# Placement of the projection and finish work relative to the attention units in the static event order

A Trainium2 kernel in raw Bass, reviewed for correctness before it was run.

## The reference

~~~python
import numpy as np
import jax
import jax.numpy as jnp
def _softmax(x, axis=-1):
    return jax.nn.softmax(x, axis=axis)
def _gelu(x):
    return jax.nn.gelu(x, approximate=True)
def _silu(x):
    return jax.nn.silu(x)
def _sigmoid(x):
    return jax.nn.sigmoid(x)
def _layernorm(x, axis=-1, eps=1e-05):
    m = jnp.mean(x, axis=axis, keepdims=True)
    v = jnp.var(x, axis=axis, keepdims=True)
    return (x - m) / jnp.sqrt(v + eps)
def _scatter_add(tgt, idx, src, axis=0):
    return tgt.at[idx].add(src)
def _segment_sum(src, seg, n):
    return jax.ops.segment_sum(src, seg, n)
kernel_name = 'mk_cond_resid_d2_seqx_r2_710a6b'
def setup_inputs(seed: int=0):
    np.random.seed(seed)
    _w = jnp.asarray
    def _rec_inputs():
        import jax
        import jax.numpy as jnp
        _rk = jax.random.key(seed)
        x = -0.0002919 + 1 * jax.random.normal(jax.random.fold_in(_rk, 1), (8, 512, 512), jnp.float32)
        _lenS = 512 - jax.random.randint(jax.random.fold_in(_rk, 7), (8,), 0, max(1, 512 // 4) + 1, jnp.int32)
        _lenS2 = 512 - jax.random.randint(jax.random.fold_in(_rk, 8), (8,), 0, max(1, 512 // 4) + 1, jnp.int32)
        cond_1024 = 0.0061147 + 1.02565 * jax.random.normal(jax.random.fold_in(_rk, 11), (8, 512), jnp.float32)
        _validS = jnp.arange(512)[None, :] < _lenS[:, None]
        _validS2 = jnp.arange(512)[None, :] < _lenS2[:, None]
        _causal = jnp.tril(jnp.ones((512, 512), dtype=bool))
        mask_Bx1x1xS_ff0 = jnp.where(jnp.ones((8, 1, 1, 512), dtype=bool), 0.0, -1000000000.0).astype(jnp.float32)
        return (x, cond_1024, mask_Bx1x1xS_ff0)
    x, cond_1024, mask_Bx1x1xS_ff0 = _rec_inputs()
    def _L0_cond_setup():
        import jax, jax.numpy as jnp
        import numpy as np
        EMBED = 512
        HEADS = 16
        HDIM = EMBED // HEADS
        MASK_OUT = -10000.0
        def _split_heads(t):
            B, T, _ = t.shape
            return t.reshape(B, T, HEADS, HDIM).transpose(0, 2, 1, 3)
        key = jax.random.key(seed)
        ks = jax.random.split(key, 12)
        B, S = (4, 1023)
        scale = 0.02
        return {'word_hidden_states': jax.random.normal(ks[0], (B, S, EMBED), jnp.float32), 'image_hidden_states': jax.random.normal(ks[1], (B, EMBED), jnp.float32), 'attention_mask': jnp.zeros((B, 1, 1, S), jnp.float32), 'c_attn_w': jax.random.normal(ks[2], (EMBED, 3 * EMBED), jnp.float32) * scale, 'c_attn_b': jnp.zeros((3 * EMBED,), jnp.float32), 'c_proj_w': jax.random.normal(ks[3], (EMBED, EMBED), jnp.float32) * scale, 'c_proj_b': jnp.zeros((EMBED,), jnp.float32), 'uk_w': jax.random.normal(ks[4], (EMBED, EMBED), jnp.float32) * scale, 'uk_b': jnp.zeros((EMBED,), jnp.float32), 'uv_w': jax.random.normal(ks[5], (EMBED, EMBED), jnp.float32) * scale, 'uv_b': jnp.zeros((EMBED,), jnp.float32)}
    _L0_cond_all = _L0_cond_setup()
    _L0_cond_in = {k: v for k, v in _L0_cond_all.items() if k in ('c_attn_w', 'c_attn_b', 'c_proj_w', 'c_proj_b', 'uk_w', 'uk_b', 'uv_w', 'uv_b')}
    del _L0_cond_all
    def _L1_cond_setup():
        import jax, jax.numpy as jnp
        import numpy as np
        N, T, D, H = (64, 256, 512, 512)
        key = jax.random.key(seed)
        k1, k2, k3, k4 = jax.random.split(key, 4)
        x = jax.random.normal(k1, (N, T, D), dtype=jnp.float32)
        h0 = jax.random.normal(k2, (N, H), dtype=jnp.float32)
        Wx = jax.random.normal(k3, (D, H), dtype=jnp.float32) / np.sqrt(D)
        Wh = jax.random.normal(k4, (H, H), dtype=jnp.float32) / np.sqrt(H)
        b = jnp.zeros((H,), dtype=jnp.float32)
        return {'x': x, 'h0': h0, 'Wx': Wx, 'Wh': Wh, 'b': b}
    _L1_cond_all = _L1_cond_setup()
    _L1_cond_in = {k: v for k, v in _L1_cond_all.items() if k in ('Wx', 'Wh', 'b')}
    del _L1_cond_all
    return {'x': x, 'cond_1024': cond_1024, 'mask_Bx1x1xS_ff0': mask_Bx1x1xS_ff0, 'L0_cond_c_attn_w': _L0_cond_in['c_attn_w'], 'L0_cond_c_attn_b': _L0_cond_in['c_attn_b'], 'L0_cond_c_proj_w': _L0_cond_in['c_proj_w'], 'L0_cond_c_proj_b': _L0_cond_in['c_proj_b'], 'L0_cond_uk_w': _L0_cond_in['uk_w'], 'L0_cond_uk_b': _L0_cond_in['uk_b'], 'L0_cond_uv_w': _L0_cond_in['uv_w'], 'L0_cond_uv_b': _L0_cond_in['uv_b'], 'L1_cond_Wx': _L1_cond_in['Wx'], 'L1_cond_Wh': _L1_cond_in['Wh'], 'L1_cond_b': _L1_cond_in['b']}
def reference(x, cond_1024, mask_Bx1x1xS_ff0, L0_cond_c_attn_w, L0_cond_c_attn_b, L0_cond_c_proj_w, L0_cond_c_proj_b, L0_cond_uk_w, L0_cond_uk_b, L0_cond_uv_w, L0_cond_uv_b, L1_cond_Wx, L1_cond_Wh, L1_cond_b):
    import jax
    import jax.numpy as jnp
    def _L0_cond_ref(word_hidden_states, image_hidden_states, attention_mask, c_attn_w, c_attn_b, c_proj_w, c_proj_b, uk_w, uk_b, uv_w, uv_b):
        import jax, jax.numpy as jnp
        import numpy as np
        EMBED = 512
        HEADS = 16
        HDIM = EMBED // HEADS
        MASK_OUT = -10000.0
        def _split_heads(t):
            B, T, _ = t.shape
            return t.reshape(B, T, HEADS, HDIM).transpose(0, 2, 1, 3)
        B, S, _ = word_hidden_states.shape
        qkv = word_hidden_states @ c_attn_w + c_attn_b
        q_word, k_word, v_word = jnp.split(qkv, 3, axis=-1)
        img = image_hidden_states[:, None, :]
        k_img = img @ uk_w.T + uk_b
        v_img = img @ uv_w.T + uv_b
        k = jnp.concatenate([k_img, k_word], axis=1)
        v = jnp.concatenate([v_img, v_word], axis=1)
        q = _split_heads(q_word)
        k = _split_heads(k)
        v = _split_heads(v)
        scores = jnp.einsum('bhqd,bhkd->bhqk', q, k) / jnp.sqrt(jnp.float32(HDIM))
        qi = jnp.arange(S)[:, None]
        kj = jnp.arange(S + 1)[None, :]
        causal = kj <= qi + 1
        scores = jnp.where(causal[None, None], scores, jnp.float32(MASK_OUT))
        zero_col = jnp.zeros(attention_mask.shape[:-1] + (1,), attention_mask.dtype)
        mask = jnp.concatenate([zero_col, attention_mask], axis=-1)
        scores = scores + mask
        attn = jax.nn.softmax(scores, axis=-1)
        out = jnp.einsum('bhqk,bhkd->bhqd', attn, v)
        out = out.transpose(0, 2, 1, 3).reshape(B, S, EMBED)
        out = out @ c_proj_w + c_proj_b
        return out
    def _L1_cond_ref(x, h0, Wx, Wh, b):
        import jax, jax.numpy as jnp
        import numpy as np
        N, T, D, H = (64, 256, 512, 512)
        xw = jnp.einsum('ntd,dh->nth', x, Wx) + b
        def step(prev_h, xw_t):
            next_h = jnp.tanh(prev_h @ Wh + xw_t)
            return (next_h, next_h)
        _, hs = jax.lax.scan(step, h0, jnp.swapaxes(xw, 0, 1))
        return jnp.swapaxes(hs, 0, 1)
    x = x + _L0_cond_ref(x, cond_1024, mask_Bx1x1xS_ff0, L0_cond_c_attn_w, L0_cond_c_attn_b, L0_cond_c_proj_w, L0_cond_c_proj_b, L0_cond_uk_w, L0_cond_uk_b, L0_cond_uv_w, L0_cond_uv_b)
    x = x + _L1_cond_ref(x, cond_1024, L1_cond_Wx, L1_cond_Wh, L1_cond_b)
    return x
_drawn_inputs = setup_inputs
def setup_inputs(seed=0):
    import zlib
    import numpy as np
    out = dict(_drawn_inputs(seed))
    spreads = {'L0_cond_c_attn_b': (0.0, 0.1),
     'L0_cond_c_proj_b': (0.0, 0.1),
     'L0_cond_uk_b': (0.0, 2.0),
     'L0_cond_uv_b': (0.0, 0.8),
     'L1_cond_b': (0.0, 0.1)}
    factors = {'L0_cond_uk_w': 8.0, 'L0_cond_uv_w': 7.353}
    for name, (base, spread) in spreads.items():
        noise = np.random.default_rng([zlib.crc32(name.encode()), seed]).standard_normal(out[name].shape)
        drawn = base * np.exp(spread * noise) if base else spread * noise
        out[name] = jnp.asarray(drawn.astype(out[name].dtype))
    for name, factor in factors.items():
        out[name] = (out[name] * factor).astype(out[name].dtype)
    return out
~~~

## The kernel before

This version passed the check below.

Parts that the change does not touch are left out, as marked.

~~~python
from contextlib import ExitStack
import concourse.bass as bass
from concourse import mybir
P = 128
Q = 32
B = 8
S = 512
D = 512
H = 16
DH = D // H
C = D // P
HC = H // C
BLOCKS = S // P
PAIRS = B // 2
TRIPS = BLOCKS * PAIRS
UNITS = 2 * H
HEADS = TRIPS * UNITS
GROUPS = HEADS // HC
STEPS = S // (BLOCKS * PAIRS)
HALF = STEPS // 2
OUTS = S // HALF
SCALE = DH ** -0.5
ROOT = DH ** 0.5
BANK = 512
PROBS = 4
TURNED = 6
TILES = 2
VTILES = 3
TURN_LAG = 4
PV_LAG = 10
F32 = mybir.dt.float32
F32R = mybir.dt.float32r
ALU = mybir.AluOpType
ACT = mybir.ActivationFunctionType
AX = mybir.AxisListType
WEIGHT_LOADS = 16 * 2
SETUP_LOADS = 16 * 11
DENSE_KINDS = ("q", "k", "v", "imgscore", "imgturn", "rowturn", "proj", "wx", "x1n", "out")
def block_of(g):
    return g // PAIRS
def main_order():
    out = []
    def project(g):
        return ([("xsplit", g, k, 0.0) for k in range(2)]
                + [e for c in (0, 1) for e in (("q", g, c, 1.4), ("k", g, c, 1.4), ("imgscore", g, c, 0.5))]
                + [("v", g, i, 1.4) for i in range(4)] + [("vstore", g, 0, 0.0)]
                + [e for c in (2, 3) for e in (("q", g, c, 1.4), ("k", g, c, 1.4), ("imgscore", g, c, 0.5))])
    def finish(g):
        last = "keep" if block_of(g) == BLOCKS - 1 else "wx"
        return ([("proj", g, c, 1.4) for c in range(C)] + [("xload", g + 2, 0, 0.0)] * (g + 2 < TRIPS)
                + [("x1n", g, e, 0.85) for e in range(2)]
                + [(last, g, c, 1.7 * (last == "wx")) for c in range(C)] + [("finished", g, 0, 0.0)])
    out += [("xload", 0, 0, 0.0), ("xload", 1, 0, 0.0), ("mskload", 0, 0, 0.0), ("mskload", 0, 1, 0.0),
            ("vimgload", 0, 0, 0.0), ("vimgload", 0, 1, 0.0)] + project(0)
    side, loads = [], [("kqload", group, 0, 0.0) for group in range(TILES)]
    loads += [("vload", group, 0, 0.0) for group in range(VTILES)]
    def flush():
        ready = {(kind, g, i) for kind, g, i, _ in out[-200:]}
        for load in list(loads):
            trip, c = load[1] // 8, load[1] % C
            after = ("k", trip, c) if load[0] == "kqload" else ("vstore", trip, 0)
            if after in ready or load[1] % 8 > C:
                out.append(load)
                loads.remove(load)
    for u in range(HEADS + 2 * H):
        g, h = divmod(u, UNITS)
        if h == 0 and g < TRIPS:
            out += side
            flush()
            side = project(g + 1) if g + 1 < TRIPS else []
        if h == 10 and g:
            side = finish(g - 1) + side
        block, h2 = divmod(u, H)
        if h2 == 8 and 0 < block <= 2 * TRIPS:
            out.append(("norm", block - 1, 0, 0.9))
            if block + 1 < 2 * TRIPS:
                out.append(("vimgload", (block + 1) // 2, (block + 1) % 2, 0.0))
        if h2 == 9 and 0 < block <= 2 * TRIPS:
            out.append(("attnlow", block - 1, 0, 0.0))
        p = block_of(min(g, TRIPS - 1))
        if u >= PV_LAG and (u - PV_LAG) % HC == 0 and u - PV_LAG < HEADS:
            v = u - PV_LAG
            out.append(("pv", v // HC, 0, 0.05 + 0.213 * (block_of(v // UNITS) + 1)))
            if v // HC + VTILES < GROUPS:
                loads.append(("vload", v // HC + VTILES, 0, 0.0))
        if TURN_LAG <= u < HEADS + TURN_LAG:
            v = u - TURN_LAG
            out.append(("turn", v, 0, 0.11 * (block_of(v // UNITS) + 1)))
        if u < HEADS:
            out.append(("score", u, 0, max(0.11, 0.053 * (p + 1)) + 0.06))
            if u % HC == HC - 1 and u // HC + TILES < GROUPS:
                loads.append(("kqload", u // HC + TILES, 0, 0.0))
            if h2 == 15 and block + 2 < 2 * TRIPS:
                out.append(("mskload", (block + 2) // 2, block % 2, 0.0))
        if 0 < block <= 2 * TRIPS:
            out += {1: [("imgprob", block - 1, 0, 0.0)], 2: [("total", block - 1, 0, 0.0)],
                    4: [("imgturn", block - 1, 0, 0.15)], 5: [("rowturn", block - 1, 0, 0.45)]}.get(h2, [])
        if g < TRIPS:
            room = UNITS - 1 - h
            take = len(side) if room == 0 else -(-len(side) // (room + 1))
            if h < 10 and g:
                take = 0
            out += side[:take]
            side = side[take:]
        else:
            out += side
            side = []
        flush()
    return out
def order():
    main = main_order()
    ends = {g: n for n, (kind, g, _, _) in enumerate(main) if kind == "finished"}
    begins = {}
    for n, (kind, g, _, _) in enumerate(main):
        if kind in ("wx", "keep"):
            begins.setdefault(g, n)
    place = {}
    for group in range((BLOCKS - 1) * PAIRS):
        first, last = ends[group + PAIRS - 1] + 1, begins[group + PAIRS]
        whole = sum(w for *_, w in main[first:last])
        done, n = 0.0, 0
        for at in range(first, last):
            done += main[at][3]
            while n < STEPS and done >= whole * (n + 0.5) / STEPS:
                place.setdefault(at, []).append(group * STEPS + n)
                n += 1
        assert n == STEPS
    events, late = [], []
    def step(t):
        nonlocal late
        events.extend(late)
        events.append(("step", t, 0))
        late = [("pre", t, 0), ("tanh", t, 0)]
        if t % HALF == 1 and t > HALF:
            late += [("out", t // HALF - 1, 0)]
    for at, (kind, g, i, _) in enumerate(main):
        if kind in ("wx", "keep"):
            events.extend(late)
            late = []
        events.append((kind, g, i))
        if len(late) and kind in ("score", "turn", "q", "k", "v", "proj", "pv", "wx", "x1n", "keep"):
            events.extend(late)
            late = []
        for t in place.get(at, []):
            step(t)
    events.append(("tail", 0, 0))
    for t in range((BLOCKS - 1) * P, S):
        step(t)
    events.extend(late)
    events.append(("out", OUTS - 1, 0))
    return events
def attention_recurrence(nc, x, cond, mask, w_qkv, b_qk, b_v, w_proj, b_proj, uk_w, uk_b, uv_w, uv_b,
                         w_x, w_h, b_h, ident_in, causal_in, headmask_in, out):
    ORDER = order()
    JOB = {}
    for kind, g, i in ORDER:
        if kind in DENSE_KINDS:
            JOB[kind, g, i] = len(JOB)
    with ExitStack() as ctx:
        def sb(name, shape, dt=F32):
            return ctx.enter_context(nc.sbuf_tensor(name, shape, dt))
        def sem(name):
            return ctx.enter_context(nc.semaphore(name))
        wqkv_hi = sb("wqkv_hi", [P, C, 3 * D], F32R)
        wqkv_lo = sb("wqkv_lo", [P, C, 3 * D], F32R)
        wproj_hi = sb("wproj_hi", [P, C, D], F32R)
        wproj_lo = sb("wproj_lo", [P, C, D], F32R)
        wx = sb("wx", [P, C, D])
        wh = sb("wh", [P, C, D])
        bqk = sb("bqk", [P, 2, C])
        bv = sb("bv", [P, D])
        bproj = sb("bproj", [P, C])
        bx = sb("bx", [P, C])
        ukb = sb("ukb", [P, C])
        ident = sb("ident", [P, P])
        causal = sb("causal", [P, P])
        xin = sb("xin", [P, 2, C, 2 * P])
        xT_hi = sb("xT_hi", [P, C, 2 * P], F32R)
        xT_lo = sb("xT_lo", [P, C, 2 * P], F32R)
        qs_hi = sb("qs_hi", [P, 2, 2 * P], F32R)
        qs_lo = sb("qs_lo", [P, 2, 2 * P], F32R)
        ks_hi = sb("ks_hi", [P, 2, 2 * P], F32R)
        ks_lo = sb("ks_lo", [P, 2, 2 * P], F32R)
        kq_tiles = sb("kq", [P, TILES, HC * (P + S)], F32R)
        vbuf = sb("vbuf", [P, 2 * D + VTILES * BLOCKS * P])
        msk = sb("msk", [P, 2, S])
        kimg = sb("kimg", [P, C, B, HC])
        kimgx = sb("kimgx", [P, C, B, 2 * HC], F32R)
        vimg = sb("vimg", [H, 2, D])
        probs = sb("probs", [P, PROBS, S])
        probsT = sb("probsT", [P, TURNED, S])
        nmax = sb("nmax", [P, 2, H])
        nimg = sb("nimg", [P, 2, 2, H])
        rowsum = sb("rowsum", [P, 2, H])
        dimg = sb("dimg", [P, 2, H])
        pimg = sb("pimg", [P, 2, H])
        total = sb("total", [P, 2, H])
        rinv = sb("rinv", [P, 2, H])
        pimgT = sb("pimgT", [H, P])
        attnT_hi = sb("attnT_hi", [P, C, 2 * P], F32R)
        attnT_lo = sb("attnT_lo", [P, C, 2 * P], F32R)
        x1T = sb("x1T", [P, C, 2 * P])
        x1nat = sb("x1nat", [P, 2, D])
        xw = sb("xw", [P, PAIRS, PAIRS, C, 2, STEPS])
        pre = sb("pre", [P, C, Q])
        hist = sb("hist", [P, 2, C, B, HALF])
        x1out = sb("x1out", [P, D])
        imgT = sb("imgT", [P, C, B])
        dense = [ctx.enter_context(nc.psum_tensor(f"dense{i}", [P, BANK], F32)) for i in range(2)]
        scores = [ctx.enter_context(nc.psum_tensor(f"scores{i}", [P, BANK], F32)) for i in range(2)]
        turned = [ctx.enter_context(nc.psum_tensor(f"turned{i}", [P, BANK], F32)) for i in range(2)]
        pv = ctx.enter_context(nc.psum_tensor("pv", [P, BANK], F32))
        rec = ctx.enter_context(nc.psum_tensor("rec", [P, BANK], F32))
        vnew = vbuf[:, 0:2 * D].rearrange("p (e d) -> p e d", e=2)
        vtile = [vbuf[:, 2 * D + n * BLOCKS * P:2 * D + (n + 1) * BLOCKS * P].rearrange("p (n d) -> p n d", d=P)
                 for n in range(VTILES)]
        rinvx = x1nat[:, 0, :].rearrange("p (h q) -> p h q", h=H)
        rbc = x1nat[:, 1, :].rearrange("p (c q) -> p c q", c=C)
        spare = probsT[:].rearrange("p a n -> p (a n)")
        uk_raw = spare[:, 0:C * D].rearrange("p (o d) -> p o d", o=C)
        uv_raw = vbuf[:, 0:C * D].rearrange("p (o d) -> p o d", o=C)
        headmask = spare[:, C * D:(C + 1) * D]
        vimg_all = spare[:, (C + 1) * D:(C + 2) * D]
        raw_proj = [spare[:, D * c:D * c + D] for c in range(C)]
        vimg_heads = x1nat[:, 0, :]
        cond_sb = x1out[0:B, :]
        image_w = [wx, wh]
        xw_flat = xw[:].rearrange("p a b c e t -> p (a b c e t)")
        W2 = 3 * D // 2
        raw_qkv = [xw_flat[:, W2 * i:W2 * (i + 1)] for i in range(5)]
        raw_qkv += [probs[:].rearrange("p a n -> p (a n)")[:, 0:W2], x1T[:].rearrange("p f t -> p (f t)")[:, 0:W2],
                    msk[:].rearrange("p e n -> p (e n)")[:, 0:W2]]
        imgTx = rbc.rearrange("p f (b h) -> p f b h", b=B)
        pre_all = pre[:].rearrange("p f q -> p (f q)")
        x1kept = xw[:].rearrange("p a b f e t -> p a b (f e t)").rearrange(
            "p a b (k f e t) -> p a b k f e t", k=2, f=C, e=2)
        x1step = vbuf[:, 0:2 * C * B * HALF].rearrange("p (k f b t) -> p k f b t", k=2, f=C, b=B)
        kq_dram = nc.dram_tensor("kq_dram", [3, PAIRS, P, C, 2, P + S], F32, kind="Internal").ap()
        v_dram = nc.dram_tensor("v_dram", [B, S, D], F32, kind="Internal").ap()
        vimg_dram = nc.dram_tensor("vimg_dram", [B, H, D], F32, kind="Internal").ap()
        x1_dram = nc.dram_tensor("x1_dram", [B, S, D], F32, kind="Internal").ap()
        weights_loaded = sem("weights_loaded")
        qkv_loaded = [sem(f"qkv_loaded{i}") for i in range(2 * C)]
        proj_loaded = sem("proj_loaded")
        bv_loaded = sem("bv_loaded")
        high_ready = sem("high_ready")
        low_ready = sem("low_ready")
        setup_loaded = sem("setup_loaded")
        setup_turned = sem("setup_turned")
        setup_copied = sem("setup_copied")
        setup_product = sem("setup_product")
        zeroed = sem("zeroed")
        image_ready = sem("image_ready")
        kimg_ready = sem("kimg_ready")
        x_loaded = [[sem(f"x_loaded{i}_{k}") for k in range(2)] for i in range(2)]
        msk_loaded = [sem(f"msk_loaded{e}") for e in range(2)]
        vimg_loaded = [sem(f"vimg_loaded{e}") for e in range(2)]
        vimg_stored = sem("vimg_stored")
        mask_scaled = sem("mask_scaled")
        mask_ready = sem("mask_ready")
        q_high = sem("q_high")
        k_high = sem("k_high")
        q_stored = [sem(f"q_stored{i}") for i in range(2)]
        k_stored = [sem(f"k_stored{i}") for i in range(2)]
        tile_loaded = [sem(f"tile_loaded{i}") for i in range(TILES)]
        v_stored = sem("v_stored")
        v_loaded = [sem(f"v_loaded{i}") for i in range(VTILES)]
        dense_ready = sem("dense_ready")
        dense_copied = [sem(f"dense_copied{i}") for i in range(2)]
        scores_ready = sem("scores_ready")
        shifted_ready = sem("shifted_ready")
        probs_ready = sem("probs_ready")
        turned_ready = sem("turned_ready")
        turned_copied = [sem(f"turned_copied{i}") for i in range(2)]
        pv_done = sem("pv_done")
        dimg_ready = sem("dimg_ready")
        pimg_ready = sem("pimg_ready")
        total_ready = sem("total_ready")
        recip_ready = sem("recip_ready")
        rinv_ready = sem("rinv_ready")
        attn_summed = sem("attn_summed")
        attn_ready = sem("attn_ready")
        attn_high = sem("attn_high")
        attn_split = sem("attn_split")
        xT_high = sem("xT_high")
        xT_low = sem("xT_low")
        x1_kept = sem("x1_kept")
        x1_set_out = sem("x1_set_out")
        x1_stored = sem("x1_stored")
        x1out_loaded = sem("x1out_loaded")
        rec_ready = sem("rec_ready")
        rec_turned = sem("rec_turned")
        pre_ready = sem("pre_ready")
        h_ready = sem("h_ready")
        out_stored = sem("out_stored")
        def folded(ap):
            return ap.rearrange("p (j f c) -> p f j c", j=C, f=C)
        def bank(kind, g, i):
            return dense[JOB[kind, g, i] % 2]
        def copied(kind, g, i):
            return dense_copied[JOB[kind, g, i] % 2]
        def wait_bank(eng, kind, g, i):
            n = JOB[kind, g, i]
            if n > 1:
# ... lines 305 to 313 left out
        def rec_bank(t):
            return scores[0] if t >= (BLOCKS - 1) * P and t % 2 == 0 else rec
        def split_product(out, hi, lo, moving_hi, moving_lo, first, last):
            pe = nc.tensor
# ... lines 318 to 324 left out
        def _(sp):
# ... lines 326 to 336 left out
            for kind, g, i in ORDER:
# ... lines 338 to 345 left out
                elif kind == "mskload":
                    if g == 0:
                        sp.wait_ge(low_ready, 2 * C)
                    else:
                        sp.wait_ge(shifted_ready, UNITS * (g - 1) + H * (i + 1))
                    sp.dma_start(msk[:, i, 0:P * (p + 1)], mask[2 * r + i, 0, 0:1, 0:P * (p + 1)]
                                 .broadcast_to([P, P * (p + 1)])).then_inc(msk_loaded[i], 16)
                elif kind == "vimgload":
                    if g == 0:
                        sp.wait_ge(vimg_stored, 16)
                    else:
                        sp.wait_ge(attn_summed, 2 * (g - 1) + i + 1)
                    sp.dma_start(vimg[:, i, :], vimg_dram[2 * r + i, :, :]).then_inc(vimg_loaded[i], 16)
                elif kind in ("q", "k"):
                    wait_copied(sp, kind, g, i)
                    if kind == "q":
                        parts, at, stored = (qs_hi, qs_hi, qs_lo), 0, q_stored
                    else:
                        parts, at, stored = (ks_hi, ks_lo, ks_hi), P * (p + 1), k_stored
                    for part, src in enumerate(parts):
# ... lines 366 to 391 left out
        def _(pool):
# ... lines 393 to 404 left out
            for kind, g, i in ORDER:
# ... lines 406 to 426 left out
                elif kind == "x1n":
                    wait_copied(pool, "x1n", g, i)
                    pool.dma_start(x1_dram[2 * r + i, P * p:P * p + P, :], x1nat[:, i, :]).then_inc(x1_stored, 16)
                elif kind == "finished" and g == PAIRS - 1:
                    load_x1(0)
                elif kind == "out":
# ... lines 433 to 441 left out
        def _(act):
# ... lines 443 to 450 left out
            for kind, g, i in ORDER:
# ... lines 452 to 457 left out
                elif kind in ("q", "k"):
                    wait_dense(act, kind, g, i)
                    n = 2 * g + i // 2
                    if kind == "q":
                        hi, t, stored, high = qs_hi, 0, q_stored, q_high
                        if g or i > 1:
                            wait_dense(act, "imgscore", *((g, i - 2) if i > 1 else (g - 1, i + 2)))
                    else:
                        hi, t, stored, high = ks_hi, 1, k_stored, k_high
                    if n:
# ... lines 468 to 470 left out
                elif kind == "score":
                    trip, u = divmod(g, UNITS)
                    n = P * (block_of(trip) + 1)
                    e, h = divmod(u, H)
                    act.wait_ge(shifted_ready, g + 1)
                    act.activation(probs[:, g % PROBS, 0:n], probs[:, g % PROBS, 0:n], ACT.Exp, scale=-1.0,
                                   bias=nmax[:, e, h:h + 1], accum_out=rowsum[:, e, h:h + 1]).then_inc(probs_ready, 1)
                elif kind == "turn" and g % 2:
                    n = P * (block_of(g // UNITS) + 1)
                    act.wait_ge(turned_ready, g + 1)
                    if g >= TURNED:
# ... lines 482 to 499 left out
                elif kind == "wx":
                    wait_dense(act, kind, g, i)
                    if i == 0 and g >= PAIRS:
                        act.wait_ge(pre_ready, STEPS * (g - PAIRS + 1))
                    cells = xw[:, r, :, i] if p % 2 == 0 else xw[:, :, r, i]
                    act.activation(cells.rearrange("p g e t -> p g e t"),
                                   bank(kind, g, i)[:, 0:2 * P].rearrange("p (e g t) -> p g e t", e=2, g=PAIRS),
# ... lines 507 to 512 left out
                elif kind == "tanh":
                    act.wait_ge(pre_ready, g + 1)
                    if g % HALF == 0 and g >= 2 * HALF:
                        wait_dense(act, "out", g // HALF - 2, 0)
                    act.activation(hist[:, g // HALF % 2, :, :, g % HALF], pre[:, :, 0:B], ACT.Tanh).then_inc(h_ready, 1)
        @block.vector
        def _(dve):
# ... lines 520 to 567 left out
            for kind, g, i in ORDER:
# ... lines 569 to 574 left out
                elif kind in ("q", "k"):
                    high, hi, lo, t = (q_high, qs_hi, qs_lo, 0) if kind == "q" else (k_high, ks_hi, ks_lo, 1)
                    dve.wait_ge(high, C * g + i + 1)
                    dve.scalar_tensor_tensor(out=lo[:, i % 2, :], in0=bank(kind, g, i)[:, 0:2 * P],
# ... lines 579 to 595 left out
                elif kind == "score":
                    trip, u = divmod(g, UNITS)
                    n = P * (block_of(trip) + 1)
                    e, h = divmod(u, H)
# ... lines 600 to 606 left out
                    dve.tensor_tensor_reduce(out=probs[:, g % PROBS, 0:n], in0=scores[g % 2][:, 0:n],
                                             in1=msk[:, e, 0:n], scale=-SCALE, scalar=nimg[:, trip % 2, e, h:h + 1],
                                             op0=ALU.add, op1=ALU.min, accum_out=nmax[:, e, h:h + 1]
                                             ).then_inc(shifted_ready, 1)
                elif kind == "turn" and g % 2 == 0:
                    n = P * (block_of(g // UNITS) + 1)
                    dve.wait_ge(turned_ready, g + 1)
                    if g >= TURNED:
# ... lines 615 to 633 left out
                elif kind == "norm":
                    dve.wait_ge(attn_summed, g + 1)
                    wait_copied(dve, "rowturn", g, 0)
                    if g > 1 and g % 2 == 0:
                        trip = g // 2 - 1
                        if block_of(trip) == BLOCKS - 1:
                            wait_dense(dve, "x1n", trip, 1)
                            dve.wait_ge(x1_kept, C * (trip - (BLOCKS - 1) * PAIRS + 1))
                        else:
                            wait_dense(dve, "wx", trip, C - 1)
                    for mine in halves(g % 2):
# ... lines 645 to 657 left out
                elif kind == "pre":
# ... lines 659 to 663 left out
                    elif g % P == 0:
                        for c in (C - 2, C - 1):
                            wait_copied(dve, "wx", b * PAIRS + PAIRS - 1, c)
                    if b == BLOCKS - 1 and s == 0:
                        set_out(r, 0)
                    dve.wait_ge(rec_ready, g + 1)
                    dve.transpose(pre_all, rec_bank(g)[:, 0:P]).then_inc(rec_turned, 1)
                    dve.wait_ge(rec_turned, g + 1)
                    if b == BLOCKS - 1:
                        dve.tensor_tensor(pre[:, :, 0:B], pre[:, :, 0:B],
                                          bx[:].unsqueeze(2).broadcast_to([P, C, B]), ALU.add).then_inc(pre_ready, 1)
                        if s == 0:
                            set_out(r, 1)
                    else:
                        cells = xw[:, :, r, :, :, s] if b % 2 == 0 else xw[:, r, :, :, :, s]
                        sums = pre[:, :, 0:B].rearrange("p f (b e) -> p f b e", e=2)
                        dve.tensor_tensor(sums, sums, cells.rearrange("p a f e -> p f a e"), ALU.add).then_inc(pre_ready, 1)
# ... lines 681 to 687 left out
        def _(pe):
# ... lines 689 to 715 left out
            for kind, g, i in ORDER:
# ... lines 717 to 719 left out
                if kind in ("q", "k"):
# ... lines 721 to 723 left out
                    for f in range(C):
                        if kind == "q" and i == 0 and f % 2 == 0:
                            pe.wait_ge(xT_low, 2 * g + f // 2 + 1)
                        last = split_product(d[:, 0:2 * P], wqkv_hi[:, f, w0:w0 + P], wqkv_lo[:, f, w0:w0 + P],
# ... lines 728 to 747 left out
                elif kind == "score":
                    trip, u = divmod(g, UNITS)
                    n = P * (block_of(trip) + 1)
                    group, j = divmod(g, HC)
# ... lines 752 to 757 left out
                elif kind == "turn":
                    p = block_of(g // UNITS)
                    pe.wait_ge(probs_ready, g + 1)
                    if g > 1:
# ... lines 762 to 765 left out
                elif kind == "pv":
# ... lines 767 to 770 left out
                    pe.wait_ge(v_loaded[g % VTILES], 16 * (g // VTILES + 1))
                    if c == 0 and g:
                        pe.wait_ge(attn_ready, 2 * (g // C))
                    for k in range(p + 1):
                        for j in range(HC):
                            last = pe.matmul(pv[Q * j:Q * j + Q, P * c:P * c + P],
                                             vtile[g % VTILES][:, k, Q * j:Q * j + Q],
                                             probsT[:, (HC * g + j) % TURNED, P * k:P * k + P],
                                             start=c == 0 and k == 0, stop=False, skip_group_check=True)
                    last.then_inc(pv_done, 1)
                elif kind == "imgturn":
# ... lines 782 to 796 left out
                elif kind == "proj":
                    if g == 0 and i == 0:
                        pe.wait_ge(low_ready, 3 * C)
                    if i == 0:
# ... lines 801 to 820 left out
                elif kind == "step":
# ... lines 822 to 837 left out
                    for f in range(C):
                        for j in range(C):
                            last = pe.matmul(d[Q * j:Q * j + B, 0:P], hist[:, before // HALF, f, :, before % HALF],
                                             wh[:, f, P * j:P * j + P], start=f == 0 and not tail, stop=f == C - 1)
                    last.then_inc(rec_ready, 1)
                elif kind == "out":
# ... lines 844 to 848 left out
def kernel(x, cond_1024, mask_Bx1x1xS_ff0, L0_cond_c_attn_w, L0_cond_c_attn_b, L0_cond_c_proj_w,
# ... lines 850 to 883 left out
    aps = {name: nc.dram_tensor(name, a.shape, mybir.dt.from_np(a.dtype), kind="ExternalInput").ap()
           for name, a in arrays.items()}
    out = nc.dram_tensor("out", (B, S, D), F32, kind="ExternalOutput").ap()
# ... lines 887 to 889 left out
~~~

## The change

The event order interleaves per-head attention units with side work: projecting the next trip's q, k and v, and finishing the previous trip (output projection, x1 transpose, recurrent input). Instead of spreading that side work a few events at a time over the units of a trip, this version emits all of it in one run after the trip's last unit. The attention units of a trip then form an uninterrupted stretch, the dense matmuls run back to back, and the slot arithmetic in `main_order` goes away.

~~~diff
--- before.py
+++ after.py
@@ -95,14 +95,11 @@
         if 0 < block <= 2 * TRIPS:
             out += {1: [("imgprob", block - 1, 0, 0.0)], 2: [("total", block - 1, 0, 0.0)],
                     4: [("imgturn", block - 1, 0, 0.15)], 5: [("rowturn", block - 1, 0, 0.45)]}.get(h2, [])
         if g < TRIPS:
-            room = UNITS - 1 - h
-            take = len(side) if room == 0 else -(-len(side) // (room + 1))
-            if h < 10 and g:
-                take = 0
-            out += side[:take]
-            side = side[take:]
+            if h == UNITS - 1:
+                out += side
+                side = []
         else:
             out += side
             side = []
         flush()
~~~

## The check

The check is the build for the chip, then a run in the instruction-level simulator with its race detector on. The run must end, and the outputs must be finite and agree with the reference within bounds. The ways it can end:

A. it passes
B. a data race: two accesses to the same memory (SBUF, PSUM or DRAM) that nothing orders, a PSUM bank conflict among them
C. a semaphore race: a wait that different increments can meet, or an increment or clear that is not ordered with a wait and can change what the wait sees
D. deadlock or hang: instructions wait on each other for ever, whether the build finds the cycle, the simulator stops, or the run times out
E. NaN or inf turns up in an output or on the way
F. wrong values: finite, but they differ from the reference by more than the check allows
G. a read of memory that was never written or still holds another tile's data, or an access out of bounds
H. the build refuses the kernel: no space, an operand or instruction that the hardware rules do not allow, or a check of the builder such as low-precision accumulation
I. the chip stops the program with an error

## The review, before the run

Every engine walks the same `ORDER`. A wait is therefore safe only if its producer stands earlier in that list, or can be reached without the waiter. The diff adds and removes no semaphore, so the question is which waits relied on the old positions.

**Old and new placement of finish(g-1).** At h == 10, for g = 1 to 14, `side = finish(g - 1) + side` holds 12 + 19 = 31 events.
- Before, 22 slots remained and the first slots took two events each. For these g, all of `finish` was out by h = 15; for trip 0, `wx(0,3)` stood at u = 47.
- Now nothing leaves `side` until `if h == UNITS - 1`, so `wx(0,3)` stands at u = 63, after `score` 63.

**norm against wx (least trusted).** `("norm", block - 1, ...)` is emitted at h2 == 8. Its DVE code contains `if g > 1 and g % 2 == 0: trip = g // 2 - 1` and then `wait_dense(dve, "wx", trip, C - 1)`.
- The first such event is norm 2, at block 3, u = 56 (trip 1, h = 24). It waits for `wx(0,3)`.
- Dense jobs in the new order: project(0) is 0–15, imgturn/rowturn(0) are 16–17, project(1) is 18–33, imgturn/rowturn(1) are 34–35, and imgturn/rowturn(2) are 36–37. Then finish(0) has proj 38–41, x1n 42–43 and wx 44–47.
- DVE therefore waits for job 47 while only jobs up to 37 precede it in the order.

**Can PE reach job 47 without DVE?** DVE stops before its `score` 56, so `shifted_ready` stays at 56.
- ACT's `score` 56 has `act.wait_ge(shifted_ready, g + 1)`, which needs 57, so it stops.
- PE's `turn` 56 is emitted at u = 60 and has `pe.wait_ge(probs_ready, g + 1)`, which needs 57 and will not be met.
- PE is in order, so u = 63 is out of reach. The two `scores` banks probably stop it sooner, at `score` 58, but that wait is not shown.

The cycle closes on shown lines, taking `wait_dense` as a wait for PE's job: DVE norm 2 → PE wx(0,3) → PE turn 56 → ACT score 56 → DVE score 56, which follows norm 2. Every later even norm has the same inversion. In the last block, norm 30 waits for `x1n(14,1)` and `x1_kept` in the same way.

**x1nat aliases.** `rinvx` and `rbc` lie in `x1nat`, which `x1n(g-1)` also fills. Total and rowturn for block 2 (u = 50, 53) now precede x1n(0), where they used to follow it. If a hidden line waits for `x1_stored` there, the stop comes a few units earlier with the same outcome. If none does, the inversion could matter for data, but the run stops before x1n(0).

**project(g+1) moved to h = 31.**
- It still precedes trip g+1's first score. The `flush()` after it emits the kqloads for groups 8(g+1) and 8(g+1)+1 and the vload for group 8(g+1).
- The `out[-200:]` window still covers the later groups: group 4 of a trip is queued about 12 units later, at roughly three events per unit.
- imgscore(g+1) writes the other `nimg[:, trip % 2]` half. The `qs`/`ks` double buffers keep their relative order. Safe.

**mskload and vimgload.** These are emitted outside `side` and their positions do not change. Safe.

**Build of the order.** `place` runs from `ends[group + 3]` to `begins[group + 4]`. Both move to h = 31 of consecutive trips, except `begins[15]`, which stays at u = 522, so the interval is positive and `assert n == STEPS` holds. `JOB` is rebuilt from the new order, so bank parity agrees across engines.

**Shapes, dtypes, numerics, space.** Unchanged by the diff.

Trip 0 and the first 24 units of trip 1 show no new unordered access in the shown lines.

Chances: A 2%, B 2%, C 1%, D 93%, E 0.3%, F 0.7%, G 0.4%, H 0.5%, I 0.1%.

Forecast: D

## The result

The version deadlocked.

~~~text
DeadlockException: Deadlock detected!
simulate(): machine quiescent with 14 timeline(s) still parked — deadlock:
  core 0 I-13111: parked on DeviceAcquire { device: Engine { engine: PE, component: WAIT_STAGE }, role: OTHER, parts: DeviceParts { mask: 65535, mode: 0 } }
  core 0 I-13111: parked on SemWait { wait: SyncWait { sync_type: semaphore, id: 147, ant_name: Some("shifted_ready"), wait_mode: sem_ge_imm, wait_value: Some(52), wait_reg: None }, receive_overhead_ns: 29 }
  core 0 I-13113: parked on DeviceAcquire { device: Engine { engine: PE, component: WAIT_STAGE }, role: OTHER, parts: DeviceParts { mask: 65535, mode: 0 } }
  core 0 I-1964: parked on SemWait { wait: SyncWait { sync_type: semaphore, id: 125, ant_name: Some("msk_loaded1"), wait_mode: sem_ge_imm, wait_value: Some(48), wait_reg: None }, receive_overhead_ns: 35 }
  core 0 I-1966: parked on DeviceAcquire { device: Engine { engine: Pool, component: WAIT_STAGE }, role: OTHER, parts: DeviceParts { mask: 65535, mode: 0 } }
  core 0 I-1968: parked on DeviceAcquire { device: Engine { engine: Pool, component: WAIT_STAGE }, role: OTHER, parts: DeviceParts { mask: 65535, mode: 0 } }
  core 0 I-2713: parked on DeviceAcquire { device: Engine { engine: Activation, component: WAIT_STAGE }, role: OTHER, parts: DeviceParts { mask: 65535, mode: 0 } }
  core 0 I-2713: parked on SemWait { wait: SyncWait { sync_type: semaphore, id: 147, ant_name: Some("shifted_ready"), wait_mode: sem_ge_imm, wait_value: Some(52), wait_reg: None }, receive_overhead_ns: 8 }
  core 0 I-2715: parked on DeviceAcquire { device: Engine { engine: Activation, component: WAIT_STAGE }, role: OTHER, parts: DeviceParts { mask: 65535, mode: 0 } }
  core 0 I-2717: parked on DeviceAcquire { device: Engine { engine: Activation, component: WAIT_STAGE }, role: OTHER, parts: DeviceParts { mask: 65535, mode: 0 } }
  core 0 I-291: parked on SemWait { wait: SyncWait { sync_type: semaphore, id: 152, ant_name: Some("pv_done"), wait_mode: sem_ge_imm, wait_value: Some(12), wait_reg: None }, receive_overhead_ns: 0 }
  core 0 I-6770: parked on SemWait { wait: SyncWait { sync_type: semaphore, id: 166, ant_name: Some("x1_stored"), wait_mode: sem_ge_imm, wait_value: Some(32), wait_reg: None }, receive_overhead_ns: 7 }
  core 0 I-6772: parked on DeviceAcquire { device: Engine { engine: DVE, component: WAIT_STAGE }, role: OTHER, parts: DeviceParts { mask: 65535, mode: 0 } }
  Core 0: PL waits for SP, SP waits for PE, PE waits for DVE, DVE waits for PL.
[cut]
~~~

## The repair

A later version passed the same check. Against the failing version:

~~~diff
--- before.py
+++ after.py
@@ -49,33 +49,35 @@
         last = "keep" if block_of(g) == BLOCKS - 1 else "wx"
         return ([("proj", g, c, 1.4) for c in range(C)] + [("xload", g + 2, 0, 0.0)] * (g + 2 < TRIPS)
                 + [("x1n", g, e, 0.85) for e in range(2)]
                 + [(last, g, c, 1.7 * (last == "wx")) for c in range(C)] + [("finished", g, 0, 0.0)])
     out += [("xload", 0, 0, 0.0), ("xload", 1, 0, 0.0), ("mskload", 0, 0, 0.0), ("mskload", 0, 1, 0.0),
             ("vimgload", 0, 0, 0.0), ("vimgload", 0, 1, 0.0)] + project(0)
     side, loads = [], [("kqload", group, 0, 0.0) for group in range(TILES)]
     loads += [("vload", group, 0, 0.0) for group in range(VTILES)]
     def flush():
-        ready = {(kind, g, i) for kind, g, i, _ in out[-200:]}
+        ready = {(kind, g, i) for kind, g, i, _ in out}
         for load in list(loads):
             trip, c = load[1] // 8, load[1] % C
             after = ("k", trip, c) if load[0] == "kqload" else ("vstore", trip, 0)
-            if after in ready or load[1] % 8 > C:
+            if after in ready:
                 out.append(load)
                 loads.remove(load)
     for u in range(HEADS + 2 * H):
         g, h = divmod(u, UNITS)
         if h == 0 and g < TRIPS:
             out += side
             flush()
-            side = project(g + 1) if g + 1 < TRIPS else []
-        if h == 10 and g:
-            side = finish(g - 1) + side
+            side = []
+        if h == 10 and g and g < TRIPS + 1:
+            side = finish(g - 1)
+        if h == UNITS - 1 and g + 1 < TRIPS:
+            side = project(g + 1)
         block, h2 = divmod(u, H)
         if h2 == 8 and 0 < block <= 2 * TRIPS:
             out.append(("norm", block - 1, 0, 0.9))
             if block + 1 < 2 * TRIPS:
                 out.append(("vimgload", (block + 1) // 2, (block + 1) % 2, 0.0))
         if h2 == 9 and 0 < block <= 2 * TRIPS:
             out.append(("attnlow", block - 1, 0, 0.0))
         p = block_of(min(g, TRIPS - 1))
         if u >= PV_LAG and (u - PV_LAG) % HC == 0 and u - PV_LAG < HEADS:
@@ -90,19 +92,19 @@
             out.append(("score", u, 0, max(0.11, 0.053 * (p + 1)) + 0.06))
             if u % HC == HC - 1 and u // HC + TILES < GROUPS:
                 loads.append(("kqload", u // HC + TILES, 0, 0.0))
             if h2 == 15 and block + 2 < 2 * TRIPS:
                 out.append(("mskload", (block + 2) // 2, block % 2, 0.0))
         if 0 < block <= 2 * TRIPS:
             out += {1: [("imgprob", block - 1, 0, 0.0)], 2: [("total", block - 1, 0, 0.0)],
                     4: [("imgturn", block - 1, 0, 0.15)], 5: [("rowturn", block - 1, 0, 0.45)]}.get(h2, [])
         if g < TRIPS:
-            if h == UNITS - 1:
+            if h in (10, UNITS - 1):
                 out += side
                 side = []
         else:
             out += side
             side = []
         flush()
     return out
 def order():
     main = main_order()
~~~

## Which parts matter

Each of these was run through the same check:

- only the part of the repair at lines 58 to 58 (from `ready = {(kind, g, i) for kind, g, i, _ in out[-200:]}`) of the failing version: deadlocked, as before
- only the part of the repair at lines 62 to 62 (from `if after in ready or load[1] % 8 > C:`) of the failing version: deadlocked, as before
- only the part of the repair at lines 99 to 99 (from `if h == UNITS - 1:`) of the failing version: passed the check

## Why

**The fault.** For g < TRIPS, `main_order` now empties `side` only at `if h == UNITS - 1:`, but `side = finish(g - 1) + side` is still built at h == 10. The x1n, wx and keep events of trip g-1 therefore move from about h = 12–15 of trip g (h = 14–19 in trip 15) to h = 31. Events whose positions did not change depend on them: `total` for the first half of trip g is at h = 18 (h2 == 2), and the matching `norm` is at h = 24 (h2 == 8).

**First trip that fails.** Before the change the slot arithmetic took two events per unit from u = 42. It placed x1n(0,0) at u = 44, x1n(0,1) at u = 45 and wx(0,3) at u = 47. After it, all of finish(0) is at u = 63. Code order is now:

- `score` 50, then `total` for block 2, at u = 50
- `score` 51 at u = 51, `score` 53 at u = 53
- pv 11 (head 44 plus the lag of 10) at u = 54, then the vload for group 14 in the same unit
- mskload (2,1) at u = 63, before `side` is appended
- x1n(0,0) and x1n(0,1) at u = 63

**The message against that order.**

- DVE waits for `x1_stored` 32, which is 16 for each x1n store of trip 0. ACT's `act.wait_ge(shifted_ready, g + 1)` is parked at 52. So `score` 50 has been shifted and `score` 51 has not. The `total` at u = 50 is the event that fits: `rinvx` lies in `x1nat`, whose stores raise `x1_stored`. The wait itself is among the lines left out.
- Pool must issue those stores. It is parked first on `msk_loaded1` 48, the third load into that half, mskload (2,1).
- SP issues mskload (2,1), but is parked earlier on `pv_done` 12, which is pv 11. That fits the load that refills group 11's v slot with group 14.
- PE is parked before pv 11, on `shifted_ready` 52. That fits `score` 53, which uses the same `scores` bank as `score` 51.
- DVE would raise `shifted_ready` to 52 at `score` 51, which stands after the `x1_stored` wait.

This is the tool's ring: "PL waits for SP, SP waits for PE, PE waits for DVE, DVE waits for PL."

**The repair.** The runs of parts decide. Changing only line 99, to `if h in (10, UNITS - 1):`, passes. It emits `side` at h = 10, so x1n(0,·) and wx(0,3) stand at u = 42, before `total` at u = 50 and `norm` at u = 56. The producers are again ahead of the waiters, so this cures the fault and silences nothing. With this line alone, project(g+1) leaves at h = 10 as well.

The two `flush` edits each deadlock alone, so neither is a cure by itself. The new `g < TRIPS + 1` test is always true, because u stops at HEADS + 2 * H and g never exceeds TRIPS. Building project(g+1) at h = 31 only keeps the projection late; that part was not run alone.

**Not settled.** A second inversion stood behind the first: `norm` 2 at u = 56 has `wait_dense(dve, "wx", trip, C - 1)`, which asks for wx(0,3). A version that removed only the `x1_stored` wait would by this order stop there; not run. The runs also do not show whether the `flush` edits are needed in the full repair.

## On a chip

Yes: the engines would hang on these waits, and the run would end in a timeout. This rests on the event order in the code, on the waits in the tool's message, on the Trainium skill's "Debugging Trainium Hangs", which names unsatisfiable semaphore waits as a cause of kernel hangs, and on "TensorE: Matmul & The Clock Gate", by which ScalarE, VectorE and GpSimdE are strict FIFO and only LDWEIGHTS moves ahead on TensorE.

## The review in hindsight

The forecast was right. The deciding step was comparing the new place of `finish(g-1)` with the unchanged `norm`: "DVE therefore waits for job 47 while only jobs up to 37 precede it in the order." It then closed the ring through ACT and PE with real unit numbers.

In the simulator DVE stopped earlier, at u = 50 rather than u = 56, on `x1_stored`. The review covered this: "If a hidden line waits for `x1_stored` there, the stop comes a few units earlier with the same outcome." That line is left out, so the earlier stop could be inferred from the `rinvx` alias but not read.

The ring it drew ran DVE, PE, ACT, while the tool's ring ran through Pool and SP. The Pool and SP links, mskload (2,1) ahead of x1n and pv 11 ahead of that, were not followed. They were not needed for the forecast.

## What to carry to other kernels

When one static list gives the program order of every engine, moving a batch of events within it is a synchronisation change even if no semaphore line is touched. For each moved producer, list the waits on it, buffer aliases included, and compare positions with real numbers for the first trip that reaches them. A wait that stands before its producer in the list is fatal once other in-order engines must pass the waiter's later work to reach that producer. Moving the batch back ahead of its first consumer was enough here; neither change to the load bookkeeping was, alone.
